# A change to a kernel

A Trainium2 kernel in Tile. Each change is traced through the code before it is run; then its result is given, and at the end why.

## The kernel

This version passes the check below. Parts that the changes do not touch are left out, as marked.

~~~python
from contextlib import ExitStack
import concourse.bass as bass
import concourse.tile as tile
from concourse import mybir
from concourse.bass import ds
from concourse.masks import make_identity
from concourse._compat import with_exitstack
F32 = mybir.dt.float32
I32 = mybir.dt.int32
BF16 = mybir.dt.bfloat16
FP16 = mybir.dt.float16
F32R = mybir.dt.float32r
AF = mybir.ActivationFunctionType
ALU = mybir.AluOpType
AX = mybir.AxisListType
ENG = mybir.EngineType
P = 128
D = 64
L = 3
T = 4
CH = T * P
# ... lines 22 to 25 left out
W = 32
BITS = 5
FAR = 2.0**100
GS = 4
LB = 4
FB = 4
BW = 4
SL = 16
WINDOWS = 22
SLOTS = WINDOWS * SL
BINS = 25
KEYED = 12
PART = SLOTS - 2 * P
# ... lines 39 to 44 stand in the diff
PAIRS = (P // (2 * SL), WINDOWS // 2, WINDOWS // 2)
LEAD = 8
REACH = (392, 416, 456, CH)
def slot(j):
    return j % 2 * (LB // 2) + j // 2
@with_exitstack
def general_path(
    ctx: ExitStack,
    tc: tile.TileContext,
# ... lines 54 to 69 left out
):
    nc = tc.nc
    N = out.shape[0]
    NB = x.shape[0] // P
    NC = dst.shape[0]
    GS = 4
    groups = [(g, min(GS, NB - g)) for g in range(0, NB, GS)]
    J = -(-NC * NB // P)
    const = ctx.enter_context(tc.tile_pool(name="const", bufs=1))
    dram = ctx.enter_context(tc.tile_pool(name="dram", bufs=1, space=bass.MemoryType.DRAM))
    state = ctx.enter_context(tc.tile_pool(name="state", bufs=1))
    psum = ctx.enter_context(tc.tile_pool(name="psum", bufs=2, space=bass.MemoryType.PSUM))
    def ps(tag):
        return psum.tile([P, 512], F32, tag=tag, name=f"ps_{tag}")
    ident = const.tile([P, P], F32, name="ident")
    make_identity(nc, ident)
    wcat = const.tile([D, L, 3 * D], F32, name="wcat")
    bcat = const.tile([P, L, 3 * D], F32, name="bcat")
    for i, (w, b) in enumerate(((Wv, bv), (Wk, bk), (Ws, bs))):
# ... lines 89 to 101 left out
    pw = ps("a")
    for i in range(L):
        nc.vector.tensor_copy(ev[:D, i, :], ident[:D, :D])
        nc.vector.tensor_copy(eq[:, i, :D], ident[:D, :D])
        nc.tensor.transpose(pw[:D, i * D : (i + 1) * D], we[:, i, :], ident[:D, :D])
# ... lines 107 to 112 left out
    src_sb = const.tile([P, NC * T], I32, name="src_sb")
# ... lines 114 to 122 left out
    with tc.tile_pool(name="plan", bufs=1) as plan:
        NK = -(-NC // P)
        rows = plan.tile([P, NK, CH], I32, name="rows")
        first = plan.tile([P, NK], F32, name="first")
        last = plan.tile([P, NK], F32, name="last")
# ... lines 128 to 135 left out
        base = plan.tile([P, NB], F32, name="base")
        nc.gpsimd.iota(base, pattern=[[P, NB]], base=0, channel_multiplier=0, allow_small_or_imprecise_dtypes=True)
        chunk = plan.tile([P, NK], F32, name="chunk")
        nc.gpsimd.iota(chunk, pattern=[[P, NK]], base=0, channel_multiplier=1, allow_small_or_imprecise_dtypes=True)
# ... lines 140 to 158 left out
        ones = plan.tile([NB, P], F32, name="ones")
# ... lines 160 to 173 left out
        shift = plan.tile([P, NB], F32, name="shift")
# ... lines 175 to 180 left out
        nc.gpsimd.iota(pair, pattern=[[1, J]], base=0, channel_multiplier=J, allow_small_or_imprecise_dtypes=True)
# ... lines 182 to 185 left out
        for b in range(NB - 1):
            past = plan.tile([P, J], F32, tag="past", bufs=2, name="past")
# ... lines 188 to 190 left out
        both = plan.tile([P, J, 2], I32, name="both")
# ... lines 192 to 213 left out
        nc.scalar.activation(var, var, AF.Sqrt, bias=eps, scale=1.0 / D)
# ... lines 215 to 219 left out
    for layer in range(L):
        table = dram.tile([NB * P, 2 * D], F32, name=f"table{layer}")
        with tc.tile_pool(name=f"node{layer}", bufs=2) as work:
            for g, n in groups:
# ... lines 224 to 236 left out
                for j in range(0, n, 2):
# ... lines 238 to 243 left out
                    bias = bcat[:, layer : layer + 1, :].to_broadcast([P, m, 3 * D])
# ... lines 245 to 254 left out
        with tc.tile_pool(name=f"ahead{layer}", bufs=1) as ahead, tc.tile_pool(name=f"edge{layer}", bufs=2) as work:
# ... lines 256 to 277 left out
            def attend(pipe, iv, loaded):
                feat, to, _ = loaded
# ... lines 280 to 334 left out
        with tc.tile_pool(name=f"post{layer}", bufs=2) as work:
# ... lines 336 to 365 left out
    with tc.tile_pool(name="end", bufs=1) as work:
# ... lines 367 to 404 left out
):
    nc = tc.nc
    N = out.shape[0]
    NB = x.shape[0] // P
    NC = dst.shape[0]
    NK = -(-NC // P)
# ... lines 411 to 425 left out
    const = ctx.enter_context(tc.tile_pool(name="const", bufs=1))
    dram = ctx.enter_context(tc.tile_pool(name="dram", bufs=1, space=bass.MemoryType.DRAM))
# ... lines 428 to 435 left out
    small = ctx.enter_context(tc.tile_pool(name="small", bufs=3))
    gates = ctx.enter_context(tc.tile_pool(name="gates", bufs=8 * LB))
    nodes = ctx.enter_context(tc.tile_pool(name="nodes", bufs=2))
    first_layer = ctx.enter_context(ExitStack())
    sorts = first_layer.enter_context(tc.tile_pool(name="sorts", bufs=2))
    def ps(tag):
        return psum.tile([P, 512], F32, tag=tag, name=f"ps_{tag}", bufs={"a": 2, "x": 2}.get(tag, 1))
    NT = NC // LB
    U0 = LEAD
    assert 2 * (WINDOWS - 1) + BW < NB <= 2 * BINS and NT % TURN == 0 and U0 % TURN == 0 and REST * LB == P
    EARLY = -(-(2 * (2 * PAIRS[0] - 1) + BW) // GS) * GS
# ... lines 447 to 449 left out
    def placed(layer, k):
        return k < NT and (layer > 0 or k >= U0)
    eaS = dram.tile([NC, D, CH], F32, name="eaS")
    eaP = dram.tile([NT, P, LB * T * D], F32, name="eaP")
    toS = dram.tile([NT, P, CH], BF16, name="toS")
    keyS = dram.tile([KEYED, NT // TURN + 1, TURN, LB, 2 * SL], FP16, name="keyS")
    xts = [x] + [dram.tile([NB * P, D], F32, name=f"x{i}") for i in range(1, L)]
    HEAD = U0 * LB * T
    src_a = const.tile([P, HEAD], I32, name="src_a")
    nc.sync.dma_start(src_a, src[:, :HEAD])
    src_b = const.tile([P, NC * T], I32, name="src_b")
    loaded, spares = {}, {}
    def fetch(layer, k):
        c0, m = batches[k]
# ... lines 464 to 470 left out
        if not placed(layer, k):
            nc.sync.dma_start(
                feat[:, :m, :, 1].rearrange("p c t d -> p (c t) d"),
                ea[c0 : c0 + m].rearrange("c (t p) d -> p (c t) d", p=P),
            )
        loaded[layer, k] = feat
        if layer and placed(layer, k):
            spares[layer, k] = later.tile([P, D], F32, name="few", bufs=FB + 1)
# ... lines 479 to 485 left out
    def indices(layer, k, c, t):
        if not placed(layer, k):
            return (src_a if not layer and k < U0 else src_b), k * LB * T + c * T + t
        return src_b, k * LB * T + (LB - 1 if c is None else t * LB + c)
# ... lines 490 to 500 left out
    def settle(layer, k):
        if layer and placed(layer, k):
            for c in range(LB):
                nc.scalar.copy(
# ... lines 505 to 507 left out
    def await_turn(layer, k):
        those = rows_wanted(layer, k)
        pending.extend((layer, k, c, t, k * LB + i * LB / len(those)) for i, (c, t) in enumerate(those))
    def release(layer, upto, copy=nc.vector.tensor_copy):
        while pending and pending[0][0] == layer and pending[0][4] < upto - 0.01:
            layer, k, c, t, _ = pending.pop(0)
            index, i = indices(layer, k, c, t)
            gate = gates.tile([P, 1], I32, name="gate")
            copy(gate, index[:, i : i + 1])
            take(layer, k, c, t, gate)
    ident = const.tile([P, P], F32, name="ident")
# ... lines 519 to 532 stand in the diff
        nc.sync.dma_start(rows[k][:n, :], dst[k * P : k * P + n, :])
        if not k:
            nc.scalar.dma_start(src_b, src)
    spare_rows = rows_now[:D, NB - 3 * L :, :]
    ke = spare_rows[:, : 2 * L].rearrange("p (h l) d -> p h l d", h=2)
    nc.scalar.dma_start(ke[:, 0], Wk.rearrange("l i o -> i l o"))
    nc.scalar.dma_start(ke[:, 1], We.rearrange("l i o -> i l o"))
    wq = spare_rows[:, 2 * L :]
# ... lines 541 to 563 left out
    spans = dram.tile([NK * P, 2], F32, name="spans")
    places = dram.tile([NC, BITS + 1, CH], BF16, name="places")
    base = const.tile([1, len(batches)], I32, name="base")
    spare_row = nodes.tile([P, 2, GS, R], F32, name="both", bufs=1).rearrange("p h j c -> p (h j c)")
    assert 5 * NC <= 4 * GS * R and NC <= GS * P
    ends = spare_row[0:1, : 2 * NC].rearrange("o (c two) -> o c two", two=2)
# ... lines 570 to 573 left out
    qq = dram.tile([P, (NB + 1) * P + BACK], F32, name="qq")
    sk = state.tile([P, NB, D + 1], F32, name="sk")
    eps = const.tile([P, 1], F32, name="eps")
    def locate(k, m):
        half = CH // 2
        for i in range(2):
            at = slice(k * CH + i * half, k * CH + (i + 1) * half)
            room = nodes.tile([P, 2, GS, P], F32, name="w", bufs=1).rearrange("p h j c -> p (h j c)")
# ... lines 582 to 605 stand in the diff
        nc.vector.tensor_copy(
            code[slot(j) * W : (slot(j) + 1) * W, j * W : j * W + BITS + 1],
            bit[slot(j) * W : (slot(j) + 1) * W, :],
        )
    pc = ps("a")
    nc.tensor.transpose(pc[:, :P], code, ident)
    codeT = const.tile([P, P], BF16, name="codeT")
    nc.vector.tensor_scalar(codeT, pc[:, :P], FAR, None, ALU.mult)
    tos = [const.tile([P, CH], BF16, name=f"to{i}") for i in range(2)]
# ... lines 615 to 620 left out
    for k in range(NK):
        n = min(P, NC - k * P)
        nc.vector.tensor_reduce(span[:n, k, 0:1], rows[k][:n, :], AX.X, ALU.min)
        nc.vector.tensor_reduce(span[:n, k, 1:2], rows[k][:n, :], AX.X, ALU.max)
    nc.vector.tensor_scalar(span, span, float(N), None, ALU.min)
    nc.scalar.dma_start(qq[:, BACK + NB * P :], empty[:, :P])
    nc.scalar.dma_start(qq[:, :BACK], empty[:, :BACK])
    nc.sync.dma_start(spans.rearrange("(k p) two -> p k two", p=P), span)
    nc.sync.dma_start(
        ends.rearrange("p c two -> p (c two)"), spans[:NC, :].rearrange("(o c) two -> o (c two)", o=1)
    )
    fours = sorts.tile([P, 2 * T * D], F32, name="eN", bufs=1)
    fours = fours[:, :P].rearrange("p (a j) -> p a j", j=LB)
    nc.vector.tensor_copy(fours, ident[:, ::LB].unsqueeze(2).to_broadcast([P, P // LB, LB]))
    nc.vector.tensor_copy(low[:, :NK], span[:, :, 0])
    nc.vector.tensor_copy(low[:, NK:], count)
    pc = ps("a")
    nc.tensor.matmul(pc[:, : NK + 1], fours.rearrange("p a j -> p (a j)"), low, start=True, stop=True)
    nc.vector.tensor_tensor(own, count, pc[:, NK : NK + 1], ALU.subtract)
    nc.vector.tensor_scalar(own, own, float(STRIDE), -float(BACK), ALU.mult, ALU.add)
    nc.vector.tensor_scalar(low[:, :NK], pc[:, :NK], own, None, ALU.add)
    def mask_out(k):
        n = min(P, NC - k * P)
        nc.vector.tensor_scalar(
            start[:n, k * CH : (k + 1) * CH], rows[k][:n], float(N), low[:n, k : k + 1], ALU.min, ALU.subtract
# ... lines 646 to 648 left out
    def widen(i):
        pw = ps("a")
        for h in range(2):
            nc.tensor.transpose(pw[:D, h * D : (h + 1) * D], ke[:, h, i, :], ident[:D, :D])
        room = sorts.tile([P, 2 * T * D], F32, name="eN", bufs=1)
        e, wqT = room[:D, :P], room[:D, P : P + D]
        nc.vector.tensor_copy(e, pw[:D, :P])
        nc.tensor.transpose(pw[:D, P : P + D], wq[:, i, :], ident[:D, :D])
        nc.vector.tensor_copy(wqT, pw[:D, P : P + D])
        nc.tensor.matmul(pw[:D, 2 * P : 3 * P], wqT, e, start=True, stop=True)
        nc.vector.tensor_scalar(eq[:, i, :], pw[:D, 2 * P : 3 * P], D**-0.5, None, ALU.mult)
        nc.tensor.matmul(pw[:, 3 * P : 3 * P + 1], e, bqT[:, i : i + 1], start=True, stop=True)
        nc.vector.tensor_scalar(be[:, i : i + 1], pw[:, 3 * P : 3 * P + 1], D**-0.5, None, ALU.mult)
        nc.tensor.matmul(pw[:D, P + D : P + D + 1], wqT, bkT[:, i : i + 1], start=True, stop=True)
        nc.tensor.matmul(
            pw[:, P + D + 1 : P + D + 2],
            bqT[:, i : i + 1].to_broadcast([D, P]),
# ... lines 666 to 669 left out
        nc.vector.tensor_scalar(ws[:, i, D:], pw[:D, P + D : P + D + 1], D**-0.5, None, ALU.mult)
        nc.vector.tensor_scalar(sb[:, i, D:], pw[:, P + D + 1 : P + D + 2], D**-0.5, None, ALU.mult)
    def judge():
        for _ in range(3):
            yield
        first, last = ends[:, :, 0], ends[:, :, 1]
        odd = nodes.tile([P, GS * P], F32, name="wT", bufs=1)[0:1].bitcast(BF16)[:, : 2 * NC]
        odd = odd.rearrange("o (k c) -> o k c", k=2)
        nc.vector.memset(odd, 0.0)
        limit = spare_row[0:1, 2 * NC :].bitcast(mybir.dt.int16)[:, :NC]
        nc.vector.memset(limit, 0.0)
        for (g, n), c in zip(groups, done):
            if c < NC:
                nc.vector.memset(limit[:, c:], float((g + n) * P))
                yield
        nc.vector.tensor_tensor(odd[:, 0, :], limit, first, ALU.is_gt)
        yield
        nc.vector.memset(limit, float((GS - 1) * P))
        for k in range(2, len(groups) + 1):
            nodes_ready = (groups[k][0] - 1) * P if k < len(groups) else NB * P
            nc.vector.memset(limit[:, LB * k :], float(nodes_ready))
            yield
        nc.vector.tensor_tensor(odd[:, 1, :], first, limit, ALU.is_gt)
        nc.vector.tensor_tensor(odd[:, 0, :], odd[:, 0, :], odd[:, 1, :], ALU.max)
        for j in range(LB):
            here = limit[:, j::LB]
            nc.vector.tensor_scalar(
                here, first[:, ::LB][:, : here.shape[1]], float(STRIDE * j - BACK), None, ALU.add
            )
        nc.vector.tensor_tensor(odd[:, 1, :], limit, first, ALU.is_gt)
        nc.vector.tensor_tensor(odd[:, 0, :], odd[:, 0, :], odd[:, 1, :], ALU.max)
        yield
        nc.vector.scalar_tensor_tensor(odd[:, 1, :], last, -float(W), limit, ALU.add, ALU.is_ge)
        nc.vector.tensor_tensor(odd[:, 0, :], odd[:, 0, :], odd[:, 1, :], ALU.max)
        yield
        if NC > 2:
            nc.vector.tensor_tensor(odd[:, 1, : NC - 2], last[:, : NC - 2], limit[:, 2:], ALU.is_ge)
        nc.vector.tensor_reduce(worst, odd.rearrange("o k c -> o (k c)"), AX.X, ALU.max)
# ... lines 708 to 856 stand in the diff
        yield
    moved = set()
    coded = set()
    class Move:
        def __init__(self, k, n):
            self.k, self.c0 = k, k * LB
            self.raw, self.rest, self.eT = [None, None], [None, None], [None, None]
            self.stamp = stamps[n % 2]
            self.hits = {}
        def load(self, i):
            self.raw[i] = sorts.tile([P, 2 * T * D], F32, name="raw", bufs=4)
            nc.sync.dma_start(
                self.raw[i].rearrange("p (c d) -> p c d", d=D),
                ea[self.c0 + 2 * i : self.c0 + 2 * i + 2].rearrange("c (t p) d -> p (c t) d", p=P),
            )
        def part(self, i, n):
            words = self.rest[i] if n else self.raw[i]
            return words.bitcast(BF16).rearrange("p (e two) -> p e two", two=2)[:, :, 0 if n == 2 else 1]
        def prepare(self, t, i):
            if t == 1:
                self.rest[i] = sorts.tile([P, 2 * T * D], F32, name="rest", bufs=4)
                nc.vector.tensor_tensor(self.rest[i], self.raw[i], self.part(i, 0), ALU.subtract)
                if not i:
# ... lines 880 to 889 stand in the diff
            t = T - 1 - s
            for c in range(2 * i, 2 * i + 2):
                hit = sorts.tile([P, REACH[t]], BF16, name=f"hit{t}", bufs=LB)
                at = self.at + c * T + t
                nc.vector.tensor_scalar(hit, ruler[:, : REACH[t]], self.pos[:, at : at + 1], None, ALU.is_equal)
                self.hits[t, c] = hit
        def products(self, ts):
            if ts[0] == T - 1:
                self.px = [ps("x") for _ in range(2)]
            for t in ts:
                for i in range(2):
                    for part in range(3):
                        for j in range(2):
                            nc.tensor.matmul(
                                self.px[i][j * D : (j + 1) * D, : REACH[t]],
# ... lines 905 to 909 left out
        def codes(self, ts):
            if ts[0] == T - 1:
                self.pm = ps("m")
            for t in ts:
                for c in range(LB):
                    nc.tensor.matmul(
                        self.pm[c * W : (c + 1) * W, : REACH[t]],
                        self.stamp[:, c * T + t, :],
# ... lines 918 to 921 left out
        def drain(self):
            self.to = sorts.tile([P, CH], BF16, name="to", bufs=1)
            nc.scalar.copy(self.to, self.pm)
            for i in range(2):
                self.eT[i] = sorts.tile([P, CH], F32, name="eT")
                nc.scalar.copy(self.eT[i], self.px[i])
            nc.scalar.dma_start(toS[self.k], self.to)
            for i in range(2):
                c = self.c0 + 2 * i
                nc.scalar.dma_start(eaS[c : c + 2].rearrange("c d e -> (c d) e"), self.eT[i])
        def across(self, i):
            pn = ps("ma"[i])
            for t in range(T):
                nc.tensor.transpose(pn[:, t * P : (t + 1) * P], self.eT[i][:, t * P : (t + 1) * P], ident)
            eN = sorts.tile([P, 2 * T * D], F32, name="eN", bufs=1)
            nc.scalar.copy(
                eN.rearrange("p (j t d) -> p t j d", j=2, d=D), pn.rearrange("p (t j d) -> p t j d", j=2, d=D)
            )
            nc.scalar.dma_start(eaP[self.k, :, 2 * i * T * D : 2 * (i + 1) * T * D], eN)
        def index(self):
            k = self.k
            pa = ps("a")
            pi = pa[:, : 1 + (T - 1) * LB]
            pk = pa[:LB, W : W + KEYED * 2 * SL]
            nc.tensor.matmul(pk, keyc, self.to[:, : KEYED * 2 * SL], start=True, stop=True)
# ... lines 947 to 950 left out
            for c in range(LB):
                nc.tensor.matmul(
                    pi[c * REST : (c + 1) * REST, 0:1], self.to[:, SLOTS : 3 * P], pickc[:, c : c + 1], start=True, stop=True
                )
            nc.vector.tensor_scalar(
                src_b[:, k * LB * T + LB - 1 : (k + 1) * LB * T], pi, float(N - 1), None, ALU.min
            )
            key = small.tile([LB, KEYED, 2 * SL], FP16, name="key", bufs=1)
            nc.scalar.copy(
                key.rearrange("c (b a) e -> c a b e", b=TURN), pk.rearrange("c (a b e) -> c a b e", b=TURN, e=2 * SL)
            )
            r = k % TURN
            for phases, job in ((slice(0, r + 1), k // TURN + 1), (slice(r + 1, TURN), k // TURN)):
                if phases.start < phases.stop:
                    those = slice(phases.start * KEYED // TURN, phases.stop * KEYED // TURN)
                    nc.scalar.dma_start(keyS[those, job, r].rearrange("q c e -> c q e"), key[:, those])
            coded.add(k)
    def sorter():
        ks = list(range(U0, NT)) + list(range(U0))
        moves = [Move(k, n) for n, k in enumerate(ks)]
        marked = []
        for move in moves:
            g = move.c0 // GC
            if not marked or marked[-1][0] != g:
                marked.append((g, move))
        halves = [(t, i) for t in range(T) for i in range(2)]
        for i in range(2):
# ... lines 978 to 984 stand in the diff
            moves[0].row(*half)
        for i in range(2):
            moves[1].load(i)
        yield
        marking = iter(())
        prior = None
        for n, move in enumerate(moves):
            after = moves[n + 1] if n + 1 < len(moves) else None
# ... lines 993 to 1005 stand in the diff
            yield
            move.codes((3, 2))
            next(marking, None)
            if prior:
                prior.across(1)
                moved.add(prior.k)
# ... lines 1012 to 1019 stand in the diff
            move.codes((1, 0))
            move.products((1, 0))
            if after:
                for t, i in halves[4:6]:
                    after.prepare(t, i)
                    if n + 2 < len(moves):
                        moves[n + 2].load(i)
            move.drain()
            yield
            prior = move
        prior.index()
        for i in range(2):
# ... lines 1032 to 1041 stand in the diff
    def split(layer, g, n):
        y = rows_now[:, g : g + n]
        those = halves[g >= EARLY][:, g - EARLY * (g >= EARLY) :][:, :n]
        nc.scalar.copy(those[:, :, 0], y)
        nc.vector.tensor_tensor(those[:, :, 1], y, those[:, :, 0], ALU.subtract)
        for b in range(g, g + n):
            halved[b] = layer
    def opening():
        those = [(g, n) for g, n in groups if g < EARLY]
        for g, n in those:
# ... lines 1052 to 1054 left out
        for g, n in those:
            split(0, g, n)
            yield
    def halve(layer, most):
        for g, n in groups:
            if most and g < 2 * (WINDOWS - 1) + BW and halved.get(g, 0) < layer < L and (layer - 1, g) in written:
                split(layer, g, n)
                most -= 1
    class Picker:
        def __init__(self, layer):
            self.layer = layer
            low = 0 if layer else U0
            self.jobs = []
            for k in range(low - TURN + 1, NT):
                for q in range(PAIRS[layer]):
                    if q % TURN == k % TURN:
                        self.jobs.append((k, max(k, low), min(k + TURN, NT), q))
            self.loads, self.aims = list(self.jobs), list(self.jobs)
            self.keys, self.hots = {}, {}
            self.aimed = 0
        def load(self):
            while self.loads and len(self.keys) < (7 if self.layer else 3):
                _, k0, k1, q = job = self.loads[0]
                if not self.layer and not coded.issuperset(range(k0, k1)):
                    return
                shape = [P, TURN * LB * 2 * SL]
                if self.layer:
                    key = later.tile(shape, FP16, name="key", bufs=7)
                else:
                    key = picks.tile(shape, FP16, name="key", bufs=3)
                a, b = self.span(job)
                nc.sync.dma_start(
                    key[:, a * 2 * SL : b * 2 * SL],
# ... lines 1088 to 1090 left out
                self.loads.pop(0)
        def span(self, job):
            _, k0, k1, _ = job
            return (0, TURN * LB) if k1 - k0 == TURN else (k0 % TURN * LB, ((k1 - 1) % TURN + 1) * LB)
        def aim(self):
# ... lines 1096 to 1098 left out
            job = self.aims.pop(0)
# ... lines 1100 to 1103 left out
            for h in range(BW):
                hot = pool.tile([P, TURN * LB, 2, SL], F32R, name="hot", bufs=BW)
                nc.vector.tensor_scalar(
                    hot[:, a:b].rearrange("p k w e -> p (k w e)"),
                    self.keys[job][:, a * 2 * SL : b * 2 * SL],
# ... lines 1109 to 1121 left out
        def bank(self, k, tag="x"):
# ... lines 1123 to 1132 left out
            for w in range(2):
                for h in range(BW):
                    block = 2 * (2 * q + w) + h
# ... lines 1136 to 1143 left out
            t, at = q // TURN, q % TURN * 2 * SL
# ... lines 1145 to 1149 left out
        def naturals(self, k, tags):
# ... lines 1151 to 1153 left out
            for ts, tag in (((0, 1), tags[0]), ((2,), tags[1])) if self.layer else (((0,), tags[0]),):
                n = P if ts[0] < 2 else PART
                pn = ps(tag)[:n, : len(ts) * LB * D].rearrange("p (t c d) -> p t c d", t=len(ts), d=D)
# ... lines 1157 to 1161 left out
                those = found[:n, :, ts[0] : ts[-1] + 1, 0]
# ... lines 1163 to 1211 left out
    def norm(t, n, i, more=False):
# ... lines 1213 to 1233 left out
        both = nodes.tile([P, 2, GS, R], F32, name="both", bufs=1)
# ... lines 1235 to 1326 left out
    def advance(those=None):
        those = active if those is None else those
# ... lines 1329 to 1331 left out
    class Unit:
# ... lines 1333 to 1365 left out
        def turned(self, back):
            kept = eaS[self.c : self.c + self.m].rearrange("c d e -> d c e")
            here = self.featT[D:, : self.m, :]
# ... lines 1369 to 1372 left out
        def turn(self, i, after=lambda: None):
# ... lines 1374 to 1407 left out
            top = small.tile([P, 1], F32, name="most")
# ... lines 1409 to 1411 left out
        def exps(self):
            n = self.rows
            self.prob = work.tile([P, CH], F32, name="prob", bufs=1)
            nc.scalar.activation(
# ... lines 1416 to 1418 left out
                bias=self.part[:n, P : P + 1],
                accum_out=self.part[:n, P + 1 : P + 2],
            )
        def weights(self):
# ... lines 1423 to 1427 left out
            copy = nc.vector.tensor_copy if self.layer else nc.scalar.copy
# ... lines 1429 to 1445 left out
        def store(self):
            for h in range(min(2, self.m)):
                n = (self.m - h + 1) // 2 * W
                at = slot(h) * W
# ... lines 1450 to 1462 left out
    for _ in first:
        pass
    for _ in rest:
# ... lines 1466 to 1497 left out
    def room(layer, k):
# ... lines 1499 to 1501 left out
        for _ in range(n):
# ... lines 1503 to 1519 left out
        def scores(self, to, bank="s", exps=True):
# ... lines 1521 to 1533 left out
        for _ in range(n):
# ... lines 1535 to 1537 left out
        for _ in range(n):
# ... lines 1539 to 1542 left out
    for layer in range(L):
# ... lines 1544 to 1547 left out
        def drip(u, n=1):
            points[0] += n
            lead = 2 * LB if not layer else min(2 * LB, LB + u)
            most = LB * (T - 1) if not layer else LB + 1
# ... lines 1552 to 1554 left out
        for u in range(NU - 3):
# ... lines 1556 to 1559 left out
            if waiting:
                active.append(waiting.pop(0))
# ... lines 1562 to 1612 left out
        more = layer + 1 < L
        for _ in sorting:
# ... lines 1615 to 1652 left out
        last = chunks[layer, u + 2]
# ... lines 1654 to 1709 left out
def kernel_body(tc: tile.TileContext, *args):
    nc = tc.nc
    with tc.tile_pool(name="flag", bufs=1) as pool:
# ... lines 1713 to 1719 left out
def kernel(**inputs):
# ... lines 1721 to 1724 left out
    N, E = x.shape[0], src.shape[0]
    NP, NC = -(-N // P) * P, -(-E // CH)
# ... lines 1727 to 1739 left out
    args = [nc.dram_tensor(n, a.shape, mybir.dt.from_np(a.dtype), kind="ExternalInput").ap() for n, a in arrays.items()]
    args.append(nc.dram_tensor("out_0", (N, D), F32, kind="ExternalOutput").ap())
# ... lines 1742 to 1745 left out
~~~

## The check

Each version is built for the chip and then run in the instruction-level simulator with its race detector on. The run must end, and the outputs must be finite and agree with the reference within bounds. A version can fail by a data race, a semaphore race, a deadlock, NaN or inf, wrong values, a read of memory that it has not written, or a refusal by the build. The simulator fills memory that was never written with NaN and refuses most reads of bytes that still belong to an earlier tile. Tile gives a tile its slot at its first write; tiles of one tag take their slots in the order in which the code first writes them, while other ready work may be reordered; a deadlock over slots is found when the kernel is built. The race detector takes semaphore waits and drains, with what follows from them, as order. Queue order serves between TensorE's matmuls and transposes, except in the row-tile case below; on another engine it does not order a compute instruction's write after an earlier compute instruction's read, whatever the distance. It also counts as data races, when nothing orders them, two engines on one PSUM bank and 32-partition quadrant, reads included; two matmuls from different row tiles of one tiling mode into one bank and quadrant; and two Pool instructions in which different Q7 cores both read or both write the same 16 partitions, the cores being counted from each operand's start partition. A wait on an engine's compute instruction covers its earlier compute instructions. Most reads of SBUF or PSUM bytes last written under another tensor's name are refused, padding included.

## Change 1, to the kernel above

~~~diff
--- before.py
+++ after.py
@@ -39,6 +39,7 @@
 REST = P - PART
 TURN = 4
 GC = 16
+RANKED = 96
 ROWS = 8
 STRIDE = W // 2
 BACK = 8
@@ -519,14 +520,12 @@
     make_identity(nc, ident)
     count = const.tile([P, 1], F32, name="count")
     nc.gpsimd.iota(count, pattern=[[0, 1]], base=0, channel_multiplier=1, allow_small_or_imprecise_dtypes=True)
-    spot = const.tile([P, T], F32, name="spot")
-    nc.gpsimd.iota(spot, pattern=[[P, T]], base=SLOTS, channel_multiplier=1, allow_small_or_imprecise_dtypes=True)
     ruler = const.tile([P, CH], FP16, name="ruler")
     nc.gpsimd.iota(ruler, pattern=[[1, CH]], base=0, channel_multiplier=0, allow_small_or_imprecise_dtypes=True)
     rank = const.tile([P, BW], F32, name="rank")
     nc.gpsimd.iota(rank, pattern=[[P, BW]], base=0, channel_multiplier=1, allow_small_or_imprecise_dtypes=True)
-    slab = const.tile([P, BINS + 1], FP16, name="slab")
-    nc.gpsimd.iota(slab, pattern=[[1, BINS + 1]], base=-1, channel_multiplier=0, allow_small_or_imprecise_dtypes=True)
+    least = const.tile([P, WINDOWS + 1], F32, name="least")
+    nc.gpsimd.iota(least, pattern=[[SL, WINDOWS + 1]], base=-1, channel_multiplier=0, allow_small_or_imprecise_dtypes=True)
     rows = [start[:, k * CH : (k + 1) * CH].bitcast(I32) for k in range(NK)]
     for k in range(NK):
         n = min(P, NC - k * P)
@@ -582,24 +581,27 @@
             place = room[:, :half]
             bits = room[:, half : half + (BITS + 1) * half // 2].bitcast(BF16)
             bits = bits.rearrange("p (b e) -> p b e", b=BITS + 1)
-            nc.vector.memset(bits[:m, BITS, :], 1.0)
+            nc.vector.memset(bits[:m, 0, :], 1.0)
             for b in reversed(range(BITS)):
                 here = start[:, at] if b == BITS - 1 else place
-                nc.vector.tensor_scalar(bits[:m, b, :], here[:m], 2.0**b, None, ALU.is_ge)
+                nc.vector.tensor_scalar(bits[:m, 1 + b, :], here[:m], 2.0**b, None, ALU.is_ge)
                 if b:
-                    nc.vector.scalar_tensor_tensor(place[:m], bits[:m, b, :], -(2.0**b), here[:m], ALU.mult, ALU.add)
+                    nc.vector.scalar_tensor_tensor(
+                        place[:m], bits[:m, 1 + b, :], -(2.0**b), here[:m], ALU.mult, ALU.add
+                    )
             nc.sync.dma_start(places[k * P : k * P + m, :, i * half : (i + 1) * half], bits[:m])
             yield
     own = const.tile([P, 1], F32, name="own")
     nc.vector.tensor_copy(own, count)
     bit = const.tile([P, BITS + 1], F32, name="bit")
     for b in (6, 5) + tuple(reversed(range(BITS))):
-        h = bit[:, min(b, BITS) : min(b, BITS) + 1]
+        row = b + 1 if b < BITS else 0
+        h = bit[:, row : row + 1]
         nc.vector.tensor_scalar(h, own, 2.0**b, None, ALU.is_ge)
         nc.vector.scalar_tensor_tensor(own, h, -(2.0**b), own, ALU.mult, ALU.add)
-    nc.vector.tensor_reduce(bit[:, BITS:], bit[:, :BITS], AX.X, ALU.add)
-    nc.vector.tensor_scalar(bit[:, BITS:], bit[:, BITS:], -1.0, None, ALU.mult)
-    nc.vector.tensor_scalar(bit[:, :BITS], bit[:, :BITS], 2.0, -1.0, ALU.mult, ALU.add)
+    nc.vector.tensor_reduce(bit[:, 0:1], bit[:, 1:], AX.X, ALU.add)
+    nc.vector.tensor_scalar(bit[:, 0:1], bit[:, 0:1], -1.0, None, ALU.mult)
+    nc.vector.tensor_scalar(bit[:, 1:], bit[:, 1:], 2.0, -1.0, ALU.mult, ALU.add)
     code = const.tile([P, P], F32, name="code")
     nc.vector.memset(code, 0.0)
     for j in range(LB):
@@ -708,149 +710,155 @@
     ve = const.tile([P, L, D], F32, name="ve")
     bvb = const.tile([P, L, D], F32, name="bvb")
     gb = const.tile([P, L - 1, 2, D], F32, name="gb")
-    ROW_ONE, ROW_P, ROW_H, ROW_B = BITS, BITS + 1, BITS + 2, BITS + 3
-    assert NT * LB <= NC and U0 >= 1
-    NG = -(-NT * LB // GC)
-    few = const.tile([P, 2, NG], F32, name="few")
-    fewest = const.tile([1, 2, NG], F32, name="fewest")
+    ROW_ONE, ROW_P, ROW_H, ROW_B = 0, BITS + 1, BITS + 2, BITS + 3
+    assert NT * LB <= NC and U0 >= 1 and NT * LB % GC == 0 and U0 * LB % GC == 0
+    ranks, rank_of = [], {}
+    subgroups = list(range(U0 * LB, NT * LB, GC))
+    for c0 in subgroups:
+        if not ranks or ranks[-1][1] == RANKED:
+            ranks.append(([], 0))
+        those, n = ranks.pop()
+        ranks.append((those + [(n, c0)], n + GC))
+    those, n = ranks.pop()
+    head = [(i, i) for i in range(0, U0 * LB, GC)]
+    ranks.append((head + [(r + U0 * LB, c0) for r, c0 in those], n + U0 * LB))
+    assert ranks[-1][1] <= P and U0 * LB % W == 0
+    for i, (those, n) in enumerate(ranks):
+        for r, c0 in those:
+            rank_of[c0 // GC] = i, r
+    lacks = const.tile([P, len(ranks)], F32, name="lacks")
     worst = const.tile([1, 1], F32, name="worst")
-    needs = const.tile([P, T], F32, name="needs")
+    most = const.tile([P, T], F32, name="reach")
     same = const.tile([P, P], BF16, name="same")
-    shift = const.tile([P, BINS], FP16, name="shift")
-    carry = sorts.tile([P, GC, BINS], FP16, name="carry", bufs=1)
-    climb = sorts.tile([P, GC, BINS], FP16, name="climb", bufs=1)
-    tri = const.tile([P, P], BF16, name="tri")
-    ones = const.tile([P, P], BF16, name="ones")
+    past = const.tile([P, CH], BF16, name="past")
     keyc = const.tile([P, LB], BF16, name="keyc")
     pickc = const.tile([P, LB], BF16, name="pickc")
     twice = const.tile([P, D], F32R, name="twice")
     kept = {0: const.tile([P, TURN * LB, P], F32R, name="kept0")}
     stamps = [const.tile([P, LB * T, W], BF16, name=f"stamp{i}") for i in range(2)]
     def tools():
-        nc.vector.memset(ones, 1.0)
         for t in range(T):
-            nc.vector.memset(needs[:, t : t + 1], float(P * (t + 1) + SLOTS - REACH[t]))
+            nc.vector.memset(most[:, t : t + 1], float(REACH[t] - 1))
+        nc.vector.memset(lacks, 0.0)
         nc.vector.tensor_copy(same, ident)
-        nc.vector.memset(shift, -float(SL) - 1.0)
-        nc.vector.memset(shift[:, WINDOWS:], -1.0)
-        nc.vector.memset(shift[:, WINDOWS + 1 :], 984.0)
-        nc.vector.memset(carry, 1.0)
-        nc.vector.memset(carry[:, :, 0], 0.0)
-        nc.vector.memset(climb, float(SL))
-        nc.vector.memset(climb[:, :, 0], -2000.0)
-        nc.vector.tensor_scalar(tri, ruler[:, :P], count, None, ALU.is_ge)
+        nc.vector.tensor_scalar(past, ruler, count, None, ALU.is_ge)
         nc.vector.tensor_tensor(twice, ident[:, :D], ident[:, D:], ALU.add)
         at = [ident[:, i::W] for i in range(ROW_B + 1)]
-        nc.vector.scalar_tensor_tensor(keyc, at[ROW_H], float(P), at[ROW_P], ALU.mult, ALU.add)
+        nc.vector.scalar_tensor_tensor(keyc, at[ROW_H], 2.0 * P, at[ROW_P], ALU.mult, ALU.add)
         nc.vector.scalar_tensor_tensor(pickc, at[ROW_B], float(P), at[ROW_P], ALU.mult, ALU.add)
         for stamp in stamps:
             nc.vector.memset(stamp, 0.0)
             nc.vector.memset(stamp[:, :, ROW_ONE], 1.0)
     marks = {}
+    ranked = {}
+    def ranking(i):
+        those, n = ranks[i]
+        seat = sorts.tile([P, CH], FP16, name="seat")[:n]
+        half = sorts.tile([P, T, P], FP16, name="half", bufs=1)
+        bins = sorts.tile([P, CH], FP16, name="bins", bufs=1)[:n]
+        served = sorts.tile([P, WINDOWS + 2], F32, name="served", bufs=1)
+        room = sorts.tile([P, 2 * T * D], F32, name="eN", bufs=1).bitcast(I32)
+        runs = []
+        for r, c0 in those:
+            if runs and runs[-1][1] + runs[-1][2] == c0:
+                runs[-1][2] += GC
+            else:
+                runs.append([r, c0, GC])
+        for r, c0, m in runs:
+            v = room[:, : m * T]
+            nc.vector.tensor_scalar(v, src_b[:, c0 * T : (c0 + m) * T], P.bit_length(), None, ALU.logical_shift_right)
+            nc.vector.tensor_copy(half[:, :, r : r + m], v.rearrange("p (c t) -> p t c", t=T))
+        pc = ps("a")[:n]
+        for t in range(T):
+            nc.tensor.matmul(pc[:, t * P : (t + 1) * P], half[:, t, :n], same, start=True, stop=True)
+        nc.scalar.copy(bins, pc)
+        nc.vector.tensor_scalar(seat, bins, float(WINDOWS), 1000.0, ALU.is_gt, ALU.mult)
+        nc.vector.memset(served[:, 0:1], -1.0)
+        def kinds_of(h):
+            kinds = sorts.tile([P, T, P], FP16, name="kinds", bufs=1)[:, :, :n]
+            nc.vector.tensor_scalar(kinds, half[:, :, :n], float(h), None, ALU.is_equal)
+            return kinds
+        kinds = kinds_of(0)
+        yield
+        for h in range(WINDOWS + 1):
+            pc = ps("a")[:n]
+            for t in range(T):
+                nc.tensor.matmul(
+                    pc[:, t * P :], kinds[:, t], past[:, : CH - t * P], start=(t == 0), stop=(t == T - 1)
+                )
+            order = sorts.tile([P, CH], FP16, name="order", bufs=1)[:n]
+            nc.scalar.activation(order, pc, AF.Identity, bias=served[:n, h : h + 1])
+            nc.vector.tensor_scalar(
+                served[:n, h + 1 : h + 2],
+                pc[:, CH - 1 :],
+                served[:n, h : h + 1],
+                float(SL * min(h + 1, WINDOWS) - 1),
+                ALU.add,
+                ALU.min,
+            )
+            if h < WINDOWS:
+                kinds = kinds_of(h + 1)
+            yield
+            nc.vector.scalar_tensor_tensor(order, bins, float(h), order, ALU.is_equal, ALU.mult)
+            nc.vector.tensor_tensor(seat, seat, order, ALU.add)
+            yield
+        left = sorts.tile([P, CH], FP16, name="order", bufs=1)[:n]
+        nc.vector.tensor_scalar(bins, bins, float(WINDOWS - 1), float(SL), ALU.min, ALU.mult)
+        nc.vector.scalar_tensor_tensor(left, seat, -float(SL), bins, ALU.add, ALU.is_ge)
+        nc.vector.tensor_tensor_scan(bins, left, left, float(SLOTS - 1), ALU.add, ALU.max)
+        yield
+        nc.vector.copy_predicated(seat, left.bitcast(mybir.dt.uint16), bins)
+        spans = small.tile([P, WINDOWS + 1 + T], F32, name="spare")[:n]
+        nc.vector.tensor_tensor(spans[:, : WINDOWS + 1], served[:n, 1:], least[:n], ALU.subtract)
+        nc.vector.tensor_tensor(spans[:, WINDOWS + 1 :], most[:n], bins[:, P - 1 :: P], ALU.subtract)
+        nc.vector.tensor_reduce(lacks[:n, i : i + 1], spans, AX.X, ALU.min)
+        ranked[i] = seat
+        yield
     def mark(g):
-        c0 = g * GC
-        m = min(GC, NT * LB - c0)
+        c0, m = g * GC, GC
         k, r0 = c0 // P, c0 % P
         S = src_b[:, c0 * T : (c0 + m) * T]
-        misc = sorts.tile([P, ROWS, GC * T], BF16, name="misc")[:, :, : m * T]
-        pos = sorts.tile([P, GC * T], F32, name="pos")[:, : m * T]
-        spare = sorts.tile([P, 5, GC * T], F32, name="spare", bufs=1)[:, :, : m * T]
-        kinds = sorts.tile([P, T, BINS + 1, GC], FP16, name="kinds", bufs=1)[:, :, :, :m]
-        counts = sorts.tile([P, 2, GC * BINS], FP16, name="bins", bufs=1)[:, :, : m * BINS]
+        misc = sorts.tile([P, ROWS, GC * T], BF16, name="misc")
+        pos = sorts.tile([P, GC * T], F32, name="pos")
+        spare = sorts.tile([P, 4, GC * T], F32, name="spare", bufs=1)
         by = "p (c t) -> p c t"
-        n = m * T
-        taken, own, whole, v, bins = [spare[:, i] for i in range(5)]
-        whole, block, bins = [t.bitcast(I32) for t in (whole, v, bins)]
+        whole, block, bins = [spare[:, i].bitcast(I32) for i in range(3)]
+        v, nearer = spare[:, 0], spare[:, 3]
         nc.vector.tensor_scalar(whole, S, P - 1, None, ALU.bitwise_and)
         nc.vector.tensor_copy(misc[:, ROW_P - 1], whole)
         nc.vector.tensor_scalar(block, S, P.bit_length() - 1, None, ALU.logical_shift_right)
         nc.vector.tensor_copy(misc[:, ROW_B - 1], block)
         nc.vector.tensor_scalar(bins, S, P.bit_length(), None, ALU.logical_shift_right)
-        half = misc[:, ROW_H - 1]
-        nc.vector.tensor_copy(half, bins)
-        yield
-        nc.vector.tensor_tensor(
-            kinds,
-            half.rearrange("p (c t) -> p t c", t=T).unsqueeze(2).to_broadcast([P, T, BINS + 1, m]),
-            slab.unsqueeze(1).unsqueeze(3).to_broadcast([P, T, BINS + 1, m]),
-            ALU.is_equal,
-        )
-        yield
-        pc = ps("a")[:, : m * BINS]
+        nc.vector.tensor_scalar(bins, bins, WINDOWS - 1, None, ALU.min)
+        nc.vector.scalar_tensor_tensor(nearer, block, 0.5, bins, ALU.mult, ALU.subtract)
+        yield
+        i, row = rank_of[g]
+        seat = ranked[i]
+        pn = ps("a")
+        each = pn[:, : 2 * T * W].rearrange("p (k t c) -> p k t c", k=2, t=T)
+        n = ranks[i][1]
+        w0 = r0 // W * W
+        w1 = min(w0 + W, NC - k * P)
         for t in range(T):
             nc.tensor.matmul(
-                pc.rearrange("p (c h) -> p h c", h=BINS), ones, kinds[:, t, :BINS], start=(t == 0), stop=(t == T - 1)
+                each[:, 0, t, :m], seat[:, t * P : (t + 1) * P], same[:n, row : row + m], start=True, stop=True
             )
-        below, lift = [counts[:, i] for i in range(2)]
-        flat = "p c h -> p (c h)"
-        nc.vector.tensor_tensor_scan(below, carry[:, :m].rearrange(flat), pc, 0.0, ALU.mult, ALU.add)
-        yield
-        nc.vector.tensor_tensor_scan(lift, climb[:, :m].rearrange(flat), below, 0.0, ALU.add, ALU.max)
-        nc.vector.scalar_tensor_tensor(lift, below, float(SL), lift, ALU.add, ALU.subtract)
-        lift = lift.rearrange("p (c h) -> p c h", h=BINS)
-        nc.vector.tensor_reduce(few[:, 1, g : g + 1], lift[:, :, : BINS - 1], AX.XY, ALU.min)
-        below = below.rearrange("p (h c) -> p h c", h=BINS)
-        nc.vector.tensor_tensor(
-            below, lift.rearrange("p c h -> p h c"), shift.unsqueeze(2).to_broadcast([P, BINS, m]), ALU.add
-        )
-        yield
-        for t in reversed(range(T)):
-            pc = ps("a")[:, : m * BINS].rearrange("p (h c) -> p h c", h=BINS)
-            for i in range(t + 1):
-                nc.tensor.matmul(pc, ones if i < t else tri, kinds[:, i, 1:], start=(i == 0), stop=False)
-            nc.tensor.matmul(pc, ones[0:1, :], below[0:1], start=False, stop=True)
-            nc.vector.tensor_tensor(kinds[:, t, 1:], pc, kinds[:, t, 1:], ALU.mult)
-            yield
-        pc = ps("a")[:, :n]
-        for h in range(BINS):
-            nc.tensor.matmul(
-                pc.rearrange(by, t=T).rearrange("p c t -> p t c"), same, kinds[:, :, 1 + h], start=(h == 0), stop=(h == BINS - 1)
+            nc.tensor.transpose(
+                each[:, 1, t, : w1 - w0],
+                start[w0:w1, k * CH + t * P : k * CH + (t + 1) * P],
+                ident[w0:w1, w0:w1],
             )
-        flags = kinds[:, :, 0].rearrange("p t c -> p c t")
-        nc.vector.tensor_scalar(flags, pc.rearrange(by, t=T), float(SL), None, ALU.is_lt)
-        nc.vector.tensor_scalar(bins, bins, WINDOWS - 1, None, ALU.min)
-        nc.vector.scalar_tensor_tensor(own, bins, float(SL), pc, ALU.mult, ALU.add)
-        nc.vector.tensor_scalar(taken, pc, 0.0, 2.0, ALU.is_lt, ALU.mult)
-        nc.vector.tensor_tensor(taken, taken, block, ALU.add)
-        nc.vector.scalar_tensor_tensor(half, bins, -2.0, taken, ALU.mult, ALU.add)
-        yield
-        yield
-        pc = ps("a")[:, :n]
-        at = pc.rearrange(by, t=T)
-        for t in range(T):
-            for i in range(t + 1):
-                nc.tensor.matmul(
-                    at[:, :, t], ones if i < t else tri, kinds[:, i, 0], start=(i == 0), stop=(i == t)
-                )
-        v = spare[:, 3]
-        nc.vector.tensor_tensor(v.rearrange(by, t=T), at, needs.unsqueeze(1).to_broadcast([P, m, T]), ALU.subtract)
-        nc.vector.tensor_reduce(few[:, 0, g : g + 1], v, AX.X, ALU.min)
-        nc.vector.tensor_tensor(
-            taken.rearrange(by, t=T), spot.unsqueeze(1).to_broadcast([P, m, T]), at, ALU.subtract
-        )
-        nc.vector.tensor_tensor(own, own, taken, ALU.subtract)
-        nc.vector.tensor_tensor(own.rearrange(by, t=T), own.rearrange(by, t=T), flags, ALU.mult)
-        nc.vector.tensor_tensor(pos, own, taken, ALU.add)
-        yield
-        v = v.rearrange(by, t=T)
-        pn = ps("a")
-        w0 = r0 // W * W
-        w = min(W, NC - k * P - w0)
-        place = pn[:, : T * w].rearrange("p (t c) -> p c t", t=T)[:, r0 - w0 : r0 - w0 + m]
-        for t in range(T):
-            nc.tensor.transpose(
-                pn[:, t * w : (t + 1) * w],
-                start[w0 : w0 + w, k * CH + t * P : k * CH + (t + 1) * P],
-                ident[w0 : w0 + w, w0 : w0 + w],
-            )
-        nc.vector.tensor_copy(v, place)
-        yield
+        nc.vector.tensor_copy(pos.rearrange(by, t=T), each[:, 0, :, :m].rearrange("p t c -> p c t"))
+        nc.vector.tensor_copy(v.rearrange(by, t=T), each[:, 1, :, r0 - w0 : r0 - w0 + m].rearrange("p t c -> p c t"))
+        yield
+        own = spare[:, 1]
+        nc.vector.scalar_tensor_tensor(own, bins, -float(SL), pos, ALU.mult, ALU.add)
+        nc.vector.scalar_tensor_tensor(misc[:, ROW_H - 1], own, 0.0, nearer, ALU.is_lt, ALU.add)
         for b in reversed(range(BITS)):
-            here = v
-            row = misc[:, b].rearrange(by, t=T)
-            nc.vector.tensor_scalar(row, here, 2.0**b, None, ALU.is_ge)
+            row = misc[:, b]
+            nc.vector.tensor_scalar(row, v, 2.0**b, None, ALU.is_ge)
             if b:
-                nc.vector.scalar_tensor_tensor(v, row, -(2.0**b), here, ALU.mult, ALU.add)
+                nc.vector.scalar_tensor_tensor(v, row, -(2.0**b), v, ALU.mult, ALU.add)
             if b == 2:
                 yield
         marks[g] = misc, pos
@@ -880,10 +888,7 @@
                     misc, self.pos = marks[self.c0 // GC]
                     self.at = (self.c0 % GC) * T
                     spots = slice(self.at, self.at + LB * T)
-                    nc.vector.tensor_copy(self.stamp[:, :, :BITS], misc[:, :BITS, spots].rearrange("p r c -> p c r"))
-                    nc.vector.tensor_copy(
-                        self.stamp[:, :, ROW_P : ROW_B + 1], misc[:, BITS:, spots].rearrange("p r c -> p c r")
-                    )
+                    nc.vector.tensor_copy(self.stamp[:, :, 1 : 1 + ROWS], misc[:, :, spots].rearrange("p r c -> p c r"))
             elif t == 2:
                 nc.vector.tensor_tensor(self.part(i, 2), self.rest[i], self.part(i, 1), ALU.subtract)
         def row(self, s, i):
@@ -978,7 +983,14 @@
             moves[0].load(i)
         tools()
         yield
-        yield from mark(marked.pop(0)[0])
+        for i, _ in enumerate(ranking(0)):
+            if i % 4 == 3:
+                yield
+        begun = 1
+        orders = ranking(begun)
+        for _ in mark(marked.pop(0)[0]):
+            pass
+        yield
         for half in halves:
             moves[0].prepare(*half)
         for half in halves[:4]:
@@ -993,13 +1005,21 @@
             if not n or moves[n - 1].c0 // GC != move.c0 // GC:
                 for _ in marking:
                     pass
-                marking = mark(marked.pop(0)[0]) if marked else iter(())
-            next(marking, None)
+                marking = iter(())
+                if marked:
+                    g = marked.pop(0)[0]
+                    if rank_of[g][0] > begun - 1:
+                        for _ in orders:
+                            pass
+                        begun += 1
+                        orders = ranking(begun) if begun < len(ranks) else iter(())
+                    marking = mark(g)
+            next(orders, None)
             if prior:
                 prior.index()
                 prior.across(0)
-            next(marking, None)
             yield
+            next(orders, None)
             for half in halves[4:]:
                 move.row(*half)
             move.products((3, 2))
@@ -1012,8 +1032,9 @@
             if after:
                 for half in halves[:4]:
                     after.prepare(*half)
-            next(marking, None)
             yield
+            if n % 2:
+                next(orders, None)
             if after:
                 for half in halves[:4]:
                     after.row(*half)
@@ -1032,10 +1053,13 @@
             prior.across(i)
         moved.add(prior.k)
         yield
-        nc.sync.dma_start(fewest, few[P - 1 :, :, :])
+        bad = small.tile([P, len(ranks)], BF16, name="bad")
+        nc.vector.tensor_scalar(bad, lacks, 0.0, None, ALU.is_lt)
+        pc = ps("a")[:1, : len(ranks)]
+        nc.tensor.matmul(pc, past[:, P : P + 1], bad, start=True, stop=True)
         last = small.tile([1, 1], F32, name="least")
-        nc.vector.tensor_reduce(last, fewest.rearrange("o k g -> o (k g)"), AX.X, ALU.min)
-        nc.vector.tensor_scalar(last, last, 0.0, None, ALU.is_lt)
+        nc.vector.tensor_reduce(last, pc, AX.X, ALU.max)
+        nc.vector.tensor_scalar(last, last, 0.0, None, ALU.is_gt)
         nc.vector.tensor_tensor(worst, worst, last, ALU.max)
         nc.vector.tensor_copy(irregular, worst)
     halved = {}
~~~

### Trace

1. Hunks in order.
- `RANKED = 96` is added.
- The iotas `spot` and `slab` go; `least` [P, 23] F32 arrives.
- `locate` and `bit`: the ones row moves from index BITS to 0.
- Constants: `ranks`, `lacks`, `most`, `past`; `keyc` scale becomes `2.0 * P`; new `ranking` (tags seat, half, bins, served, eN, kinds, order, spare; PSUM tag "a").
- `mark` is rewritten: one `ps("a")` tile takes matmuls and transposes through `each`.
- `prepare`: one copy into `stamp[:, :, 1:9]`.
- `sorter`: `ranking` generators are interleaved with the moves; the final flag comes from a matmul over `bad`.

2. Row layout. `ROW_ONE` = 0, bits 1..5, `ROW_P, ROW_H, ROW_B` = 6, 7, 8. `misc` rows 0..4 hold bits and rows 5, 6, 7 hold P, H, B; the copy shifts them to stamp columns 1..8. `locate` writes ones at 0 and bits at `1 + b`; `bit` holds the negated sum at 0 and signs at 1..5. Column 0 serves as scratch for b = 6, 5 before the reduce overwrites it. The three layouts agree.

3. `ranks`. U0·LB = 32, divisible by 16 and by W. Subgroups start at 32 in steps of 16, six per rank. The last rank gains the head at rows 0 and 16, so n ≤ 128. N and NC are not printed; the asserts on NB give 46 < NB ≤ 50, and `NT * LB % GC == 0` follows from `NT % TURN == 0`. `ranking(1)` needs two ranks, so NT·LB > 128; NC itself is not printed.

4. `ranking`, initial writes. `room` is tag eN, 512 I32 columns; the longest run is 96 chunks, 384 columns. `half[:, :, r:r+m]` covers columns 0..n. Every reader slices `:n`. `served[:, 0:1]` is set, and column h+1 is written on `:n` before trip h+1 reads it. `lacks` is zeroed in `tools`. No unwritten byte is read here.

5. Does a later ranking read `src_b` after `index` overwrote it? `index` writes columns k·16+3 to (k+1)·16 for move k only. Ranking i+1 copies its columns at its first `next(orders)`, in trip n of the first move of rank i's last group at the latest; `mark(g)` runs one group ahead of its moves. The head moves come last in `ks`. All reads precede the overwrite in program order.

6. Counting matmuls. t = 0 writes `pc[:, 0:512]` with `start`, t = 1..3 add onto columns t·128 onward with `past[:, :CH - t*P]`, where `past[p, j]` = (j ≥ p). This gives an inclusive running count in one bank of 512 columns. K is 128 for all four, one row tile. The stationary operand is FP16 and the moving one BF16; the removed code paired `ones` BF16 with `kinds` FP16, and both are 2-byte, but the Trainium skill does not say whether the builder limits the pairing.

7. The ScalarE activation and the VectorE `tensor_scalar` both read `pc` in one bank. Both accesses belong to one tile, and Tile serialises same-bank pairs of two engines, which closes the collision.

8. Seats. Bin h starts at `served[h]`+1, and the clamp caps `served[h+1]` at 16·min(h+1, 22)−1. With 512 entries over about 24 bins, about 21 per bin, bin 0 seats 0..20 and those ≥ 16 get `left` = 1 through `seat - 16 >= 16*min(bin,21)`. The scan `(left + state) max left` from 351 numbers them 352 upward; at most 512 stays exact in FP16. Bins above 22 get 1000 and are also left. Bin 22 starts at ≤ 352; an entry at 351 lands in window 21 with block 44 or 45, inside BW = 4 blocks from 42. `nearer` = block/2 − bins, plus 1 when seated one window lower, times 256 matches the old `2*…` times 128. The arithmetic holds.

9. Slots. `seat` has two slots: ranking i+1's seat takes rank i−1's slot, whose last `mark` was drained by `for _ in marking` earlier. `kinds` and `order` (bufs=1) are read in program order before their successors are written. In `ranking`, each "a" tile is fully read before the yield. In `mark`, `pn` is read by both copies before the yield. No slot cycle appears. The removed `kinds` [4, 26, 16] FP16, `carry`, `climb` and `counts` offset most of the growth; the total cannot be formed.

10. `mark`, the PSUM tile. `each` spans columns 0..255 of `pn`, one bank. Per t the loop issues
`nc.tensor.matmul(each[:, 0, t, :m], seat[:, t*P:(t+1)*P], same[:n, row:row+m], ...)`, contraction over n partitions from 0, then
`nc.tensor.transpose(each[:, 1, t, :w1-w0], start[w0:w1, ...], ident[w0:w1, w0:w1])`, 32 partitions from w0.
First mark: g = 2, c0 = 32, w0 = 32, n = 96. The matmul runs with K = 96 at row 0, the full-height mode; the transpose is a 32-row tile at row 32. All four transposes of one mark share w0, so within the 32-row mode there is one row tile per `pn`. The matmul and transpose are in different tiling modes, and the detector counts only different row tiles of one mode.

11. The last rank. Could n be small enough to share the mode? n = 32 + remainder, where the remainder is 16..96, so n is 48..128; K is never ≤ 32. The one exception is a tail transpose with `w1 - w0` below 32, still a 32-row tile. The modes differ on every trip. What remains uncertain is the statement "queue order serves between TensorE instructions, except across row tiles": row 0 and row w0 are different tile positions. The Trainium skill, in "PSUM — Partial Sum Buffer", reports the measured collision for different row tiles of one tiling mode, and quotes more broadly that different row tiles cannot share a bank at once. The accesses here touch disjoint columns (0..127 and 128..255), so only the bank rule could apply, and its wording in the check is limited to one mode.

12. Written-bits in `pn`: each instruction starts and stops alone, clearing bits and not data, so earlier columns survive. The reads take `:m` of the matmul part and `r0-w0 : r0-w0+16` of the transposed part, both written.

13. Operand legality. `tensor_scalar(bins, bins, WINDOWS-1, min)` on I32 is carried over. `scalar_tensor_tensor` mixes I32 and F32 inputs in SBUF from partition 0. `copy_predicated` has a uint16 mask with bits 0x3C00 or 0, all operands from partition 0. Each VectorE op has at most one PSUM input. `row = misc[:, b]` rebinds after the matmuls used it.

14. Final flag. `past[:, 128]` is all ones; `bad` sums over partitions into `pc[:1]`. If `lacks` is negative the general path runs, which still gives results. `small` tags "spare" and "bad" are new there.

15. No certain fault is found. The riskiest new access is the pairing of K = n matmuls with 32-row transposes in the one bank of `pn`; `n + U0 * LB` ≥ 48 keeps them in different modes. Space and builder checks on mixed dtypes remain open. A pass is forecast, with a bank race second.

Verdict before the run: it passes the check (chance of passing: 57 in 100).

### Result

The version passed the check. It also gave the right result on a Trainium2 chip.

## Why change 1 passed

A near version failed with a data race:

~~~text
PsumBankConflict: PSUM bank conflict (core 0): PE WRITE(ps_a_967) and the earlier PE WRITE(ps_a_967) both use PSUM bank 1, partitions 0-31, and nothing orders them: the earlier instruction is PE instruction #260 and engine PE is only synchronized with PE instructions through #258. PSUM collision: two Tensor Engine matmuls from different row tiles (stationary operands at SBUF partitions 0 and 32, tiling mode 32x128) write the same PSUM bank quadrant (partitions 0-127 and 0-127) without ordering. The PE array runs different row tiles of one tiling mode concurrently; on trn2 this is NRT error 1004 (PSUM_COLLISION) at 4 or more fp32 columns per matmul and silently wrong sums at 1-2 columns.
[cut]
~~~

From that version to this one:

~~~diff
--- before.py
+++ after.py
@@ -837,9 +837,10 @@
         pn = ps("a")
         each = pn[:, : 2 * T * W].rearrange("p (k t c) -> p k t c", k=2, t=T)
-        s0, w0 = row // W * W, r0 // W * W
-        s1, w1 = min(s0 + W, ranks[i][1]), min(w0 + W, NC - k * P)
+        n = ranks[i][1]
+        w0 = r0 // W * W
+        w1 = min(w0 + W, NC - k * P)
         for t in range(T):
             nc.tensor.matmul(
-                each[:, 0, t, : s1 - s0], seat[s0:s1, t * P : (t + 1) * P], same[s0:s1, s0:s1], start=True, stop=True
+                each[:, 0, t, :m], seat[:, t * P : (t + 1) * P], same[:n, row : row + m], start=True, stop=True
             )
             nc.tensor.transpose(
@@ -848,5 +849,5 @@
                 ident[w0:w1, w0:w1],
             )
-        nc.vector.tensor_copy(pos.rearrange(by, t=T), each[:, 0, :, row - s0 : row - s0 + m].rearrange("p t c -> p c t"))
+        nc.vector.tensor_copy(pos.rearrange(by, t=T), each[:, 0, :, :m].rearrange("p t c -> p c t"))
         nc.vector.tensor_copy(v.rearrange(by, t=T), each[:, 1, :, r0 - w0 : r0 - w0 + m].rearrange("p t c -> p c t"))
         yield
~~~

The weakest place is the tile `pn = ps("a")` in `mark`: one PSUM bank takes, for each t, a matmul into `each[:, 0, t, :m]` and a transpose into `each[:, 1, t, : w1 - w0]`, both writing from partition 0.

The deciding rule comes from the message: the PE array runs different row tiles of one tiling mode concurrently, so queue order does not separate two of them in one bank and quadrant. The Trainium skill, "PSUM — Partial Sum Buffer", reports that collision as measured.

The near version read `seat[s0:s1, ...]` and `same[s0:s1, s0:s1]`, at most 32 rows from `row // W * W`. Its first `mark` has g = 2, row = 0, r0 = 32, so s0 = 0 and w0 = 32. These match "partitions 0 and 32, tiling mode 32x128"; the pair is a matmul and a transpose of this loop, and the message does not name t.

This version contracts over all rows, `seat[:, t * P : (t + 1) * P]` against `same[:n, row : row + m]` with `n = ranks[i][1]`. That n is 96 for a full rank and 48 to 128 for the last, so the matmul leaves the 32-row mode, and the four transposes share one w0. The chip run gave the right result; no chip result of the near version is shown.

The trace in hindsight. Steps 10 and 11 decided it: n of 96, or 48 to 128, against 32-row transposes at one w0, the pair the near version broke. Step 8 is right in "Bin 22 starts at ≤ 352; an entry at 351": the clamp gives `served[22]` ≤ 16·22−1 = 351 and `lacks` demands `served[22] - least[21]` ≥ 0 with `least[21]` = 335, so bin 22 starts from 336 to 352. Step 8's "about 21 per bin" and step 9's space remark were guesses; step 3 rested on the unprinted NC. The result settles space, the FP16 with BF16 matmul pairing of step 6, and step 11's doubt about mixed modes, for these inputs.

To carry over. When a change puts two TensorE writes, matmuls or transposes, into one PSUM tile, note each one's contraction height and SBUF start partition. Two of one tiling mode that start at different row tiles and write the same bank and quadrant are not ordered by the queue.
